# A change to a kernel

A Trainium2 kernel in raw Bass. Each change is traced through the code before it is run; then its result is given, and at the end why.

## The inputs

The reference program's inputs, by name, type and shape:

~~~text
x: float32 [8, 128, 128]
ctx_1024: float32 [8, 128, 128]
mask_Bx1xSxS2_if1: int32 [8, 1, 128, 128]
mask_BxSx1_ff1: float32 [8, 128, 1]
L0_xattn_Wv: float32 [128, 128]
L0_xattn_bv: float32 [128]
L0_xattn_Wk: float32 [128, 128]
L0_xattn_bk: float32 [128]
L0_xattn_Wq: float32 [128, 128]
L0_xattn_bq: float32 [128]
L0_xattn_Wo: float32 [128, 128]
L0_xattn_bo: float32 [128]
L0_xattn_rel_emb: float32 [128, 128]
L0_ffn_clip_x: float32 [1]
L0_ffn_clip_down: float32 [1]
L0_ffn_w_gate: float32 [352, 128]
L0_ffn_w_up: float32 [352, 128]
L0_ffn_w_down: float32 [128, 352]
L1_xattn_wq_w: float32 [128, 128]
L1_xattn_wq_b: float32 [128]
L1_xattn_wk_w: float32 [128, 128]
L1_xattn_wk_b: float32 [128]
L1_xattn_wv_w: float32 [128, 128]
L1_xattn_wv_b: float32 [128]
L1_xattn_wo_w: float32 [128, 128]
L1_xattn_wo_b: float32 [128]
L1_ffn_wqkv: float32 [2, 128, 1536]
L1_ffn_q_scale: float32 [2, 64]
L1_ffn_k_scale: float32 [2, 64]
L1_ffn_wo: float32 [2, 512, 128]
L1_ffn_ln_g: float32 [2, 128]
L1_ffn_ln_b: float32 [2, 128]
L1_ffn_w1: float32 [2, 128, 682]
L1_ffn_b1: float32 [2, 682]
L1_ffn_w2: float32 [2, 341, 128]
L1_ffn_b2: float32 [2, 128]
~~~

## The kernel

This version passes the check below. Parts that the changes do not touch are left out, as marked.

~~~python
from contextlib import ExitStack
import numpy as np
import concourse.bass as bass
from concourse import mybir
F32 = mybir.dt.float32
BF16 = mybir.dt.bfloat16
I32 = mybir.dt.int32
ALU = mybir.AluOpType
ACT = mybir.ActivationFunctionType
AX = mybir.AxisListType
P = 128
NB = 8
T = NB * P
H, D = 16, 8
G, HG = 2, 8
LH, LD = 8, 64
# ... lines 17 to 20 left out
QC = 8
NCH = P // QC
# ... lines 23 to 28 left out
SOFT = 1.0 / float(np.sqrt(np.float32(D)))
C_IDENT, C_SHIFT, C_BAND, C_ROWMASK, C_ROT, C_END = 0, 128, 256, 384, 392, 392 + 256
# ... lines 31 to 33 left out
F_QKV, F_WO, F_W1, F_W2, F_B1, F_B2, F_LN, F_SC, F_END = 0, 1536, 2048, 2730, 3114, 3120, 3248, 3250, 3250 + 128
def cross_attention_pack(wq, wk, wv, wo, bq, bk, bv, bo, rel=None, am=None):
# ... lines 36 to 39 left out
    if rel is not None:
        at = np.clip(np.clip(np.arange(256) - 127, -64, 64) + 64, 0, 127)
        ext = rel[at].T.reshape(G, 64, 256)
# ... lines 43 to 47 left out
def constants():
# ... lines 49 to 53 left out
    c[:, C_ROWMASK:C_ROWMASK + HG] = (np.arange(P)[:, None] % 64) // D == np.arange(HG)[None]
# ... lines 55 to 63 left out
    rot = [8.0 * cos * scale, 8.0 * sin * scale * sign, cos / scale, sin / scale * sign]
    c[:, C_ROT:C_ROT + 256] = np.concatenate(rot, 1)
    return c
def build(nc, x_d, ctxT_d, maskT_d, const_d, l0_d, ffn0_d, l1_d, f_d, out_d):
    with ExitStack() as stack:
        def sb(name, shape, dt=F32):
            return stack.enter_context(nc.sbuf_tensor(name, [P, *shape], dt))
        sems = {}
        def sem(name):
            if name not in sems:
# ... lines 74 to 80 stand in the diff
        const = sb("const", [C_END])
        w_x = sb("w_x", [A_END])
        w_f0 = sb("w_f0", [Q_END])
        w_f = sb("w_f", [2, F_END])
        ident = const[:, C_IDENT:C_IDENT + P]
# ... lines 86 to 93 left out
        blk = sb("blk", [3, HG, NB, P], BF16)
        part = sb("part", [2, T], BF16)
        blk16 = blk[:, :, :, :, :].rearrange("p a b c d -> p (a b c d)")
        RSIZE = RING * 2 * NB * QC * HG
        ring = blk16[:, 0:RSIZE].rearrange("p (r b n q h) -> p r b n q h", r=RING, b=2, n=NB, q=QC)
# ... lines 99 to 105 stand in the diff
        O = sb("O", [NB, P])
        OT = sb("OT", [NB, P])
        high_b = O[:, 0:4, :].rearrange("p n q -> p (n q)").bitcast(BF16)
        maskT = OT[:, :, :].rearrange("p n q -> p (n q)").bitcast(I32)
        rec = sb("rec", [NB, HG])
# ... lines 111 to 118 left out
        V1 = st3[:, :, :, :].rearrange("p k g t -> p (k g t)").bitcast(F32)[:, 0:NB * H * (D + 1)]\
            .rearrange("p (n h d) -> p n h d", n=NB, h=H)
# ... lines 121 to 129 left out
        wtmp = full[:, 2, 0:I0]
# ... lines 131 to 139 left out
        m1 = sb("m1", [2, HG])
        lneg = sb("lneg", [2, LH], BF16)
        tabs = sb("tabs", [2, 2, 2, LD])
# ... lines 143 to 148 left out
        def view(base, at, *shape):
            size = int(np.prod(shape))
            names = "abcd"[:len(shape)]
# ... lines 152 to 157 stand in the diff
        big = PT[:, :]
        HID0 = view(big, 0, 3, T)
        hq = view(big, 3072, 1536).bitcast(BF16).rearrange("p (a b) -> p a b", a=3)
        xq = view(big, 4608, 512).bitcast(BF16)
        silu = view(big, 5120, 2, 512)
        S1 = view(big, 0, 2, T)
        P1 = view(big, 2048, 2, T)
# ... lines 165 to 171 stand in the diff
        SQ = view(blkf, 4096, T)
        T2 = view(blkf, 5120, T)
        QT = view(blkf, 6144, 2, 4, P)
        KT = view(blkf, 7168, 2, 4, P)
        VL = view(blkf, 9216, 3, LH, LD + 1)
        LO = view(blkf, 10776, 2, 512)
        LOT = full[:, 0, 0:512].rearrange("p (a b) -> p a b", a=4)
        hT = full[:, 1, :].rearrange("p (n t) -> p n t", n=NB)
        block = stack.enter_context(nc.Block())
        @block.sync
        def _(sp):
# ... lines 183 to 185 left out
            sp.dma_start(const[:, :], const_d).then_inc(sem("const_in"), 16)
            sp.dma_start(maskT, maskT_d).then_inc(sem("mask_in"), 16)
            sp.dma_start(w_f0[:, :], ffn0_d).then_inc(sem("ffn0_in"), 16)
            sp.dma_start(w_f[:, 0, :], f_d[0]).then_inc(sem("f_in"), 16)
            sp.dma_start(w_f[:, 1, :], f_d[1]).then_inc(sem("f_in"), 16)
            sp.wait_ge(sem("st_set"), 3)
            sp.dma_start(w_x1, l1_d).then_inc(sem("l1_in"), 16)
            for done, lo, hi in ((2, 0, 4), (3, 4, 6), (4, 6, 8)):
                sp.wait_ge(sem("result"), done)
                sp.dma_start(out_d[:, lo:hi, :], Z[:, lo:hi, :]).then_inc(sem("stored"), 16)
            sp.wait_ge(sem("stored"), 48)
        @block.tensor
        def _(pe):
            mm, tr = nc.tensor.matmul, nc.tensor.transpose
            def add(out, l, r, start=False):
                return mm(out, l, r, start=start, stop=False, skip_group_check=True)
            def transpose_norm(k):
                for n in range(NB):
                    pe.wait_ge(sem("y"), NB * k + n + 1)
                    i = tr(ps[:, 6 + n // 4, (n % 4) * P:(n % 4 + 1) * P], Y[:, n, :], ident)
                    if n % 4 == 3:
                        i.then_inc(sem("yT_ps"), 1)
            def project(wx, w, src, g, which):
                for c in range(2):
                    i = mm(ps[:, 2 * which + c, :], wx[:, w + P * g:w + P * (g + 1)],
                           src[:, 512 * c:512 * (c + 1)], start=True, stop=True)
                i.then_inc(sem("proj_ps"), 1)
            def values(a):
                for n in range(NB):
                    i = mm(ps[:, (6, 4)[a] + n // 4, (n % 4) * P:(n % 4 + 1) * P], ctxT[:, P * n:P * (n + 1)],
                           (w_x[:, A_WV:A_WV + P], w_x1[:, B_WV:B_WV + P])[a], start=(n % 4 == 0), stop=True, skip_group_check=True)
                i.then_inc(sem("v_ps"), 1)
            def turn_first_o(h):
                pe.wait_ge(sem("o_norm"), 3 + h)
                pe.wait_ge(sem("proj"), 5)
                for n in range(4 * h, 4 * h + 4):
                    i = tr(ps[:, h, (n % 4) * P:(n % 4 + 1) * P], O[:, n, :], ident)
                i.then_inc(sem("oT_ps"), 1)
# ... lines 224 to 229 left out
            def turn_second_o(h):
                pe.wait_ge(sem("o_norm"), 8 + 4 * h)
# ... lines 232 to 236 left out
            def project_second_o(h):
                pe.wait_ge(sem("oT"), 3 + h)
                for n in range(4 * h, 4 * h + 4):
                    i = mm(ps[:, 7, (n % 4) * P:(n % 4 + 1) * P], OT[:, n, :], w_x1[:, B_WO:B_WO + P],
                           start=(n % 4 == 0), stop=True, skip_group_check=True)
# ... lines 242 to 245 left out
            pe.wait_ge(sem("const_in"), 16)
# ... lines 247 to 254 left out
            def score_chunk(c):
                g, q = c // NCH, (c % NCH) * QC
                if c >= 4:
                    pe.wait_ge(sem("expd"), c - 3)
# ... lines 259 to 261 left out
                elif c == 2:
                    pe.wait_ge(sem("proj"), 4)
                elif c == NCH:
                    pe.wait_ge(sem("st_set"), 3)
                pe.wait_ge(sem("ring"), c + 1)
                bank = ps[:, c % 4, :].rearrange("p (n q h) -> p n q h", q=QC, n=NB)
                add(bank, ident_b[:, :], pen_b[:, :, q:q + QC].rearrange("p n (q o) -> p n q o", o=1)
                    .to_broadcast([P, NB, QC, HG]), start=True)
# ... lines 270 to 272 left out
                for i in range(QC):
# ... lines 274 to 277 left out
            def turn_chunk(c):
# ... lines 279 to 283 left out
                for j in range(4):
                    i = tr(turned_b[:, c % 2, P * j:P * (j + 1)], St_b[:, c % 2, P * j:P * (j + 1)], ident_b[:, :])
                i.then_inc(sem("turned"), 1)
            def shift_chunk(c):
                pe.wait_ge(sem("chunk_max"), c + 1)
                for j in range(4):
# ... lines 290 to 310 stand in the diff
                if c < G * NCH:
                    score_chunk(c)
                if 1 <= c <= G * NCH:
# ... lines 314 to 329 stand in the diff
                    project(w_x1, B_WK, ctxT, 0, 0)
# ... lines 331 to 339 stand in the diff
                for t, r in enumerate(FT0):
                    pe.wait_ge(sem("wq"), 3 * m + t + 1)
                    i = tr(ps[:, 4, 192 * m + 64 * t:192 * m + 64 * t + r // 2].bitcast(BF16),
# ... lines 343 to 345 left out
            for t, r in enumerate(FT0):
                tr(ps[0:r, 5, 64 * t:64 * (t + 1)].bitcast(BF16),
                   wd_i[:, P * t:P * t + r], ident_b[:, :])
            mm(ps[:, 5, 192:192 + P], wsc[:, 6:7].to_broadcast([P, P]), ident, start=True, stop=True).then_inc(sem("wqT_ps"), 1)
            turn_first_o(1)
            project_first_o(1)
            transpose_norm(1)
            def spread_max(k):
                pe.wait_ge(sem("pmax"), k + 1)
                tr(ps[0:1, 5, 0:P], pmax[:, k:k + 1], ident).then_inc(sem("pmaxT"), 1)
                pe.wait_ge(sem("gmax"), k + 1)
                mm(ps[:, 5, P:P + 1], ones[0:1, :], gmax[0:1, k:k + 1], start=True, stop=True).then_inc(sem("spread"), 1)
            pe.wait_ge(sem("wqT"), 6)
            spread_max(0)
            for u in range(6):
# ... lines 361 to 365 left out
                for m in range(2):
                    i = mm(ps[0:r, 2 * (u % 2) + m, :], wqT[:, m, P * t:P * t + r],
# ... lines 368 to 370 left out
            for n in range(NB):
                if n % 4 == 0:
                    pe.wait_ge(sem("hq"), 3 * (n // 4 + 1))
                for t, r in enumerate(FT0):
                    i = mm(ps[:, 6 + n // 4, (n % 4) * P:(n % 4 + 1) * P], hq[0:r, t, P * n:P * (n + 1)],
                           wdT[0:r, t, :], start=(n % 4 == 0 and t == 0), stop=(t == 2), skip_group_check=True)
                if n % 4 == 3:
                    i.then_inc(sem("down_ps"), 1)
            def queries1(h):
                for n in range(4 * h, 4 * h + 4):
                    pe.wait_ge(sem("y"), 2 * NB + n + 1)
                    i = tr(ps[:, 6 + h, (n % 4) * P:(n % 4 + 1) * P], Y[:, n, :], ident)
                i.then_inc(sem("yT_ps"), 1)
                pe.wait_ge(sem("yT"), 5 + h)
                mm(ps[:, 4 + h, :], w_x1[:, B_WQ:B_WQ + P], YT[:, 512 * h:512 * (h + 1)], start=True, stop=True)\
                    .then_inc(sem("proj_ps"), 1)
            def scores1(n, c):
                if n == 0:
                    pe.wait_ge(sem("proj"), 6)
                    pe.wait_ge(sem("key_blocks"), 1)
                else:
                    pe.wait_ge(sem("less_max"), 2 * n - 1 + c)
                if n == 4:
                    pe.wait_ge(sem("proj"), 7)
                for g in range(G):
                    r = 64 * g
                    i = mm(ps[:, 2 * c + g, :].rearrange("p (h k) -> p h k", h=4),
                           full[r:r + 64, 2, P * n:P * (n + 1)], kblk[r:r + 64, 4 * c:4 * c + 4, n, :],
                           start=True, stop=True)
                i.then_inc(sem("scores1"), 1)
            def turn1(u):
                pe.wait_ge(sem("exp1"), u + 1)
                if u == 0:
                    pe.wait_ge(sem("proj"), 7)
                for c in range(2):
                    if u >= 1:
                        pe.wait_ge(sem("pt1"), 2 * (u - 1) + c + 1)
                    for j in range(4):
                        i = tr(ps[:, 4 + c, P * j:P * (j + 1)], S1[:, u % 2, P * (4 * c + j):P * (4 * c + j + 1)], ident)
                    i.then_inc(sem("turned1"), 1)
            def weigh1(u):
# ... lines 412 to 414 left out
                for h in range(HG):
                    g, r = h // 4, 32 * (h % 4)
                    at = (D + 1) * (1 + 2 * (H * n + HG * g + 4 * c + h % 4) - g)
# ... lines 418 to 423 left out
            def turn_back(n):
                pe.wait_ge(sem("o_taken"), n + 1)
                if n >= 1:
                    pe.wait_ge(sem("o_norm"), 4 + n)
# ... lines 428 to 434 left out
            def turn_z(h):
                if h == 0:
                    pe.wait_ge(sem("o_norm"), 9)
# ... lines 438 to 514 left out
            def weigh(i):
                pe.wait_ge(sem("qkv_read"), i + 1)
                for h in range(LH):
# ... lines 518 to 520 left out
                    m = mm(ps[:, 5 + h // 4, 65 * (h % 4):65 * (h % 4 + 1)], P1[:, i % 2, P * h:P * (h + 1)],
                           VL[:, i % 3, s, :], start=(h % 4 == 0), stop=True, skip_group_check=True)
                m.then_inc(sem("lo_ps"), 1)
            def shift_tokens(i, q):
# ... lines 525 to 529 left out
                mm(ps[:, 3, 0:P].rearrange("p (n e) -> p n e", n=2), const[:, C_SHIFT:C_SHIFT + P],
                   Z[:, 2 * j:2 * j + 2, 64:128], start=True, stop=True).then_inc(sem("shift_ps"), 1)
            def turn_norm(i, q):
                j = q % 4
                pe.wait_ge(sem("lexp"), min(i + 1, 2 * NB))
                for n in range(2):
                    pe.wait_ge(sem("y"), 3 * NB + 2 * q + n + 1)
                    t = tr(ps[:, 3, P * n:P * (n + 1)], Y[:, 2 * j + n, :], ident)
                t.then_inc(sem("yT_ps"), 1)
            def hidden(i, q):
# ... lines 540 to 546 left out
                for t, r in enumerate(FT1):
                    for m in range(2):
                        x = mm(ps[0:r, t, 256 * m:256 * (m + 1)], w_f[:, l, F_W1 + HID * m + P * t:F_W1 + HID * m + P * t + r],
                               YT[:, 256 * j:256 * (j + 1)], start=(m == 0), stop=True, skip_group_check=True)
                    x.then_inc(sem("w1_ps"), 1)
            def down(i, q):
# ... lines 553 to 557 left out
                for n in range(2):
                    for t, r in enumerate(FT1):
                        m = mm(ps[:, 7, P * n:P * (n + 1)], HG_[0:r, t, P * (2 * j + n):P * (2 * j + n + 1)],
                               w_f[0:r, l, F_W2 + P * t:F_W2 + P * (t + 1)], start=(n == 0 and t == 0), stop=(t == 2),
                               skip_group_check=True)
                m.then_inc(sem("w2_ps"), 1)
            queries1(0)
            scores1(0, 0)
# ... lines 566 to 576 stand in the diff
                    turn_second_o(0)
# ... lines 578 to 586 stand in the diff
                if n == 6:
                    turn_z(0)
                if 1 <= n <= 4 or n == 7:
                    turn_back(n - 1)
# ... lines 591 to 597 left out
            for i in range(2 * NB):
# ... lines 599 to 621 left out
                if i + 1 < 2 * NB:
                    if i >= 3 and i % 2 == 1:
                        pe.wait_ge(sem("halves"), (i - 3) // 2 + 1)
# ... lines 625 to 633 left out
            pe.wait_ge(sem("halves"), 7)
# ... lines 635 to 639 left out
            pe.wait_ge(sem("halves"), 8)
# ... lines 641 to 644 left out
        def _(dve):
            v = nc.vector
            done = [0]
            def step(i):
                i.then_inc(sem("dve_steps"), 1)
                done[0] += 1
            def settle():
                dve.wait_ge(sem("dve_steps"), done[0])
# ... lines 653 to 663 left out
            def normalise(k, src, dst, name, lo, hi):
# ... lines 665 to 667 left out
                for n in range(lo, hi):
                    v.tensor_scalar(dst[:, n, :], src[:, n, :], mv[:, n, 0:1], rstd[:, n:n + 1],
                                    ALU.subtract, ALU.mult).then_inc(sem(name), 1)
            def newton(x, r, tmp, out):
                step(v.tensor_tensor(tmp[:, 0, :], r, r, ALU.mult))
                settle()
                step(v.scalar_tensor_tensor(tmp[:, 1, :], tmp[:, 0, :], -0.5, x, ALU.mult, ALU.mult))
                settle()
                step(v.scalar_tensor_tensor(out, tmp[:, 1, :], 1.5, r, ALU.add, ALU.mult))
                settle()
            def split_key_step(k):
                if k == 0:
                    step(v.tensor_tensor(rest[:, :], full[:, 1, :], stU[:, 1, :], ALU.subtract))
                elif k == 1:
                    step(v.tensor_copy(stW[:, 1, :], rest[:, :]))
                elif k == 2:
# ... lines 684 to 686 left out
            def split_query_step(k):
                if k == 0:
                    step(v.tensor_copy(high_b, full[:, 3, :]))
                elif k == 1:
                    step(v.tensor_tensor(rest[:, :], full[:, 3, :], high_b, ALU.subtract))
                elif k == 2:
                    step(v.tensor_copy(part1[:, 0, :], rest[:, :]))
                elif k == 3:
# ... lines 695 to 698 left out
            def set_ring(c):
                g, q = c // NCH, (c % NCH) * QC
                src = (part, part1)[g][:, :, :].rearrange("p b (n t o) -> p (b n) t o", n=NB, o=1)[:, :, q:q + QC, :]
                keep = const[:, C_ROWMASK:C_ROWMASK + HG].rearrange("p (x y h) -> p x y h", x=1, y=1)
                v.tensor_tensor(ring[:, c % RING, :, :, :, :].rearrange("p b n q h -> p (b n) q h"),
                                src.to_broadcast([P, 2 * NB, QC, HG]), keep.to_broadcast([P, 2 * NB, QC, HG]),
                                ALU.mult).then_inc(sem("ring"), 1)
# ... lines 706 to 712 stand in the diff
                    if c == 0:
# ... lines 714 to 730 stand in the diff
                x = X[:, 4 * c:4 * c + 4, :]
                v.tensor_tensor(x, ps[:, (2 + c, 7)[a], :].rearrange("p (n e) -> p n e", n=4), x, ALU.add)\
                    .then_inc(sem("res_added"), 1)
                dve.wait_ge(sem("res_added"), 4 * a + c + 1)
            def quantise(src, inv, tmp, out, name=None):
                step(v.tensor_scalar(tmp, src, inv, MAGIC, ALU.mult, ALU.add))
# ... lines 737 to 741 left out
            def quantise_raw(src, inv, tmp, name):
                step(v.tensor_scalar(tmp, src, inv, MAGIC, ALU.mult, ALU.add))
                settle()
                v.tensor_scalar(tmp, tmp, MAGIC - QMAX - 1.0, MAGIC + QMAX, ALU.max, ALU.min).then_inc(sem(name), 1)
            def key_block(h):
                if h == 0:
                    dve.wait_ge(sem("proj"), 5)
                i = v.tensor_scalar(kblk[:, h, :, :], full[:, 0, :].rearrange("p (n t) -> p n t", n=NB),
                                    const[:, C_ROWMASK + h:C_ROWMASK + h + 1], None, ALU.mult)
                if h < HG - 1:
# ... lines 752 to 754 left out
            def quantise_weight(k):
                if k == 0:
                    dve.wait_ge(sem("ffn0_in"), 16)
                r = P if k == 6 else FT0[k % 3]
                src = w_f0[:, Q_WD:Q_WD + I0] if k == 6 else w_f0[0:r, Q_WG + P * k:Q_WG + P * (k + 1)]
                out = wd_i[:, :] if k == 6 else wq_i[0:r, k // 3, k % 3, :]
                tmp = wtmp if k == 6 else wtmp[0:r, 0:P]
                sc, inv = wsc[0:r, k:k + 1], winv[0:r, k:k + 1]
                step(v.tensor_reduce(sc, src, AX.X, ALU.max, apply_absolute_value=True))
                settle()
                step(v.tensor_scalar(sc, sc, 1.0 / QMAX, None, ALU.mult))
                settle()
# ... lines 767 to 773 stand in the diff
            step(v.memset(hmax[:, :], 0.0))
            dve.wait_ge(sem("x_in"), 16)
            norm(0, X, Y, "y")
            dve.wait_ge(sem("const_in"), 16)
            step(v.tensor_copy(ident_b[:, :], ident))
            step(v.tensor_scalar(negid_b[:, :], ident, -1.0, None, ALU.mult))
            v.tensor_copy(band_b[:, :], const[:, C_BAND:C_BAND + P]).then_inc(sem("consts_b"), 1)
# ... lines 781 to 791 left out
            v.tensor_scalar(pen_b[:, :, :].rearrange("p n q -> p (n q)"), maskT, 0, MASKED,
                            ALU.is_equal, ALU.mult).then_inc(sem("penalties"), 1)
# ... lines 794 to 809 left out
            settle()
            step(v.tensor_copy(part[0:64, 0, :], high_b[0:64, :]))
            settle()
            dve.wait_ge(sem("query_high"), 1)
            for c in range(RING - 1):
# ... lines 815 to 822 stand in the diff
                v.tensor_reduce(mneg[:, c % 2, :], turned_b[:, c % 2, :].rearrange("p (j k) -> p j k", j=4),
                                AX.X, ALU.max).then_inc(sem("chunk_max"), 1)
                if c + RING - 1 < G * NCH:
                    if c >= 1:
                        dve.wait_ge(sem("scores"), c)
                    if c + RING - 1 == NCH:
# ... lines 829 to 837 left out
                    split_key_step(c - 8)
                if c == NCH + 1:
                    dve.wait_ge(sem("clip_exp"), 1)
                    step(v.tensor_scalar(sig[:, :], clipe[:, :], 1.0, None, ALU.add))
                    settle()
                    step(v.reciprocal(sig[:, :], sig[:, :]))
                for k in {27: (0,), 28: (1,), 29: (2, 3), 30: (4, 5), 31: (6,)}.get(c, ()):
                    quantise_weight(k)
            step(v.memset(V1[:, :, :, D:D + 1], 1.0))
            take_values(1)
            for h in range(3):
                key_block(h)
            divide(1, 0)
            for h in range(3, 6):
                key_block(h)
            divide(1, 1)
# ... lines 854 to 864 left out
            def activation_scale(k):
# ... lines 866 to 869 left out
                step(v.tensor_scalar(asc[:, k:k + 1], ps[:, 5, P:P + 1], sig[:, k:k + 1], 1.0 / QMAX, ALU.mult, ALU.mult))
                settle()
                step(v.reciprocal(ainv[:, k:k + 1], asc[:, k:k + 1]))
# ... lines 873 to 877 left out
            v.tensor_scalar(gusc[:, :], wsc[:, 0:6], asc[:, 0:1], None, ALU.mult).then_inc(sem("gu_scale"), 1)
            dve.wait_ge(sem("gu_scale"), 1)
            for h in range(6, HG):
                key_block(h)
            for u in range(6):
# ... lines 883 to 885 left out
                v.scalar_tensor_tensor(h, ps[0:r, 2 * (u % 2) + 1, :], gusc[0:r, 3 + t:4 + t], silu[0:r, u % 2, :],
                                       ALU.mult, ALU.mult).then_inc(sem("hid"), 1)
# ... lines 888 to 912 left out
            def divide_batch(n):
# ... lines 914 to 918 left out
                v.tensor_tensor(O[:, n, :].rearrange("p (k x d) -> p x k d", k=2, d=D), o[:, :, :, 0:D],
                                r.rearrange("p x (k o) -> p x k o", o=1).to_broadcast([P, H // 2, 2, D]),
                                ALU.mult).then_inc(sem("o_norm"), 1)
            for u in range(G * NB):
                s = ps[:, 2 * (u % 2):2 * (u % 2) + 2, :].rearrange("p b (h k) -> p (b h) k", k=P)
                dve.wait_ge(sem("scores1"), u + 1)
# ... lines 925 to 941 left out
            def rotate(i):
# ... lines 943 to 946 left out
                if i == 0:
                    dve.wait_ge(sem("tables"), 1)
# ... lines 949 to 963 left out
            def unit_norm(i):
# ... lines 965 to 967 left out
                v.tensor_tensor(r, r, lr[:, :].rearrange("p (h o) -> p h o", o=1).to_broadcast([P, 2 * LH, LD]),
                                ALU.mult).then_inc(sem("rope"), 1)
# ... lines 970 to 975 left out
            def add_output(i):
# ... lines 977 to 980 left out
                v.tensor_tensor(Z[:, n, :], ps[:, 7, 0:P], Z[:, n, :], ALU.add).then_inc(sem("z"), 1)
            def divide_output(i):
# ... lines 983 to 988 left out
                v.tensor_tensor(LO[:, i % 2, :].rearrange("p (h b d) -> p b h d", b=2, h=4), o[:, :, :, 0:LD],
                                lrec[:, :].rearrange("p (b h o) -> p b h o", b=2, h=4).to_broadcast([P, 2, 4, LD]),
                                ALU.mult).then_inc(sem("lo_norm"), 1)
            def gate(q):
                l, j = divmod(q, 4)
                for t, r in enumerate(FT1):
                    dve.wait_ge(sem("gelu"), 3 * q + t + 1)
                    v.scalar_tensor_tensor(HG_[0:r, t, 256 * j:256 * (j + 1)], ps[0:r, t, 0:256],
                                           w_f[0:r, l, F_B1 + t:F_B1 + t + 1], gelu[0:r, (3 * q + t) % 4, :],
                                           ALU.add, ALU.mult).then_inc(sem("ghid"), 1)
# ... lines 999 to 1005 left out
            def quarter_moments(q):
                dve.wait_ge(sem("halves"), q + 1)
# ... lines 1008 to 1049 left out
        def _(act):
            a = nc.scalar.activation
            done = [0]
            def step(i):
                i.then_inc(sem("act_steps"), 1)
                done[0] += 1
# ... lines 1056 to 1061 left out
            def norm_root(k):
                if k == 0:
                    lo, hi = 0, NB
                elif k < 7:
# ... lines 1066 to 1070 left out
            def take_projection(k, w, slot, bank, bias, first=None):
# ... lines 1072 to 1075 left out
                a(full[:, slot, :], src, ACT.Identity, bias=w[:, bias:bias + 1]).then_inc(sem("proj"), 1)
# ... lines 1077 to 1081 left out
            def take_output(k, c):
                act.wait_ge(sem("oT_ps"), 2 * k + c + 1)
                a(OT[:, 4 * c:4 * c + 4, :], ps[:, (c, 7)[k], :].rearrange("p (n e) -> p n e", n=4), ACT.Copy)\
# ... lines 1085 to 1090 left out
            a(relX[0:64], relU[0:64], ACT.Copy).then_inc(sem("lower"), 1)
# ... lines 1092 to 1096 left out
            a(high_b, ps[:, 2:4, :].rearrange("p b c -> p (b c)"), ACT.Identity,
              bias=w_x[:, A_BQK:A_BQK + 1]).then_inc(sem("proj"), 1)
            act.wait_ge(sem("proj"), 2)
            a(part[64:128, 1, :], high_b[64:128, :], ACT.Copy).then_inc(sem("query_high"), 1)
# ... lines 1101 to 1107 stand in the diff
                    a(clipe[:, :], w_f0[:, Q_CLIP:Q_CLIP + 2], ACT.Exp, scale=-1.0).then_inc(sem("clip_exp"), 1)
                if i < G * NCH:
                    act.wait_ge(sem("scores"), i + 1)
                    if i >= 2:
                        act.wait_ge(sem("turned"), i - 1)
                    a(St_b[:, i % 2, :], ps[:, i % 4, :], ACT.Copy).then_inc(sem("st_copied"), 1)
# ... lines 1114 to 1124 stand in the diff
                a(wqT[:, m, :], ps[:, 4, 192 * m:192 * m + I0 // 2].bitcast(BF16), ACT.Copy).then_inc(sem("wqT"), 1)
            take_output(0, 1)
            norm_root(1)
            act.wait_ge(sem("wqT_ps"), 2)
            for t, r in enumerate(FT0):
                a(wdT[0:r, t, :], ps[0:r, 5, 64 * t:64 * (t + 1)].bitcast(BF16), ACT.Copy).then_inc(sem("wqT"), 1)
            norm_root(2)
            a(sdrow[:, :], ps[:, 5, 192:192 + P], ACT.Copy).then_inc(sem("wqT"), 1)
# ... lines 1133 to 1151 left out
            for c in range(2):
# ... lines 1153 to 1156 left out
                a(full[:, 2, 512 * c:512 * (c + 1)], ps[:, 4 + c, :], ACT.Identity, bias=w_x1[:, B_BQK:B_BQK + 1])\
                    .then_inc(sem("proj"), 1)
            def take_turned_z(h):
                act.wait_ge(sem("zT_ps"), h + 1)
                z = ps[:, 7, :].rearrange("p (n t) -> p n t", n=4)
                step(a(hT[0:64, 4 * h:4 * h + 4, :], z[0:64], ACT.Copy))
                a(hT[64:128, 4 * h:4 * h + 4, 1:P], z[64:128, :, 0:P - 1], ACT.Copy).then_inc(sem("zT"), 1)
            def take_next_z(q):
# ... lines 1165 to 1167 left out
                step(a(hT[0:64, 2 * j:2 * j + 2, :], z[0:64], ACT.Copy))
                a(hT[64:128, 2 * j:2 * j + 2, 1:P], z[64:128, :, 0:P - 1], ACT.Copy).then_inc(sem("zT"), 1)
# ... lines 1170 to 1182 left out
            def take_turned_o(i):
# ... lines 1184 to 1186 left out
                a(LOT, ps[:, 7, :].rearrange("p (j t) -> p j t", j=4), ACT.Copy).then_inc(sem("loT"), 1)
            def take_turned_qk(i):
# ... lines 1189 to 1192 left out
                a(KT[:, i % 2, :, :], ps[:, 6, :].rearrange("p (j k) -> p j k", j=4), ACT.Copy).then_inc(sem("kT"), 1)
# ... lines 1194 to 1198 left out
            def take_turned_p(i):
                for c in range(2):
# ... lines 1201 to 1203 left out
                    a(P1[:, i % 2, 512 * c:512 * (c + 1)], ps[:, 5 + c, :], ACT.Copy).then_inc(sem("p_turned"), 1)
# ... lines 1205 to 1208 left out
            def take_shifted_half(q):
# ... lines 1210 to 1212 left out
                a(O[:, 2 * j:2 * j + 2, 64:128], ps[:, 3, 0:P].rearrange("p (n e) -> p n e", n=2), ACT.Copy)\
                    .then_inc(sem("halves"), 1)
            def take_quarter_norm(q):
                l, j = divmod(q, 4)
                act.wait_ge(sem("yT_ps"), 7 + q)
                a(YT[:, 256 * j:256 * (j + 1)], ps[:, 3, 0:256], ACT.Identity, bias=w_f[:, l, F_LN + 1:F_LN + 2],
                  scale=w_f[:, l, F_LN:F_LN + 1]).then_inc(sem("yT"), 1)
            def take_gelu(q):
                l = q // 4
                for t, r in enumerate(FT1):
# ... lines 1223 to 1226 left out
                    a(gelu[0:r, u % 4, :], ps[0:r, t, 256:512], ACT.Gelu,
                      bias=w_f[0:r, l, F_B1 + 3 + t:F_B1 + 4 + t]).then_inc(sem("gelu"), 1)
            def take_batch(n):
# ... lines 1230 to 1232 left out
                a(OU[:, n % 2, :], ps[:, 6, 0:2 * P], ACT.Copy).then_inc(sem("o_taken"), 1)
            U = G * NB
            for u in range(U + 1):
                if u >= 1:
                    w = u - 1
                    for c in range(2):
# ... lines 1239 to 1241 left out
                        a(P1[:, w % 2, 512 * c:512 * (c + 1)], ps[:, 4 + c, :], ACT.Copy).then_inc(sem("pt1"), 1)
# ... lines 1243 to 1303 left out
            take_quarter_norm(7)
            take_gelu(7)
        @block.gpsimd
# ... lines 1307 to 1312 stand in the diff
            pool.wait_ge(sem("l0_in"), 16)
            pool.wait_ge(sem("scores"), NCH + 2)
            add_bias(0, w_x[:, A_BO:A_BO + P], NB)
            pool.wait_ge(sem("f_in"), 32)
            pool.wait_ge(sem("const_in"), 16)
            rot = const[:, C_ROT:C_ROT + 256].rearrange("p (s c j) -> p c s j", s=2, c=2)
            for l in range(2):
                sc = w_f[:, l, F_SC:F_SC + P].rearrange("p (s j) -> p s j", s=2)
                g_.tensor_tensor(tabs[:, l, 0, :, :], rot[:, 0], sc, ALU.mult).then_inc(sem("pool_steps"), 1)
                for k in (0, 32):
                    i = g_.tensor_tensor(tabs[:, l, 1, :, k:k + 32], rot[:, 1, :, k:k + 32], sc[:, :, 32 - k:64 - k], ALU.mult)
                    i.then_inc(sem("tables") if l == 1 and k == 32 else sem("pool_steps"), 1)
            pool.wait_ge(sem("key_blocks"), 1)
            g_.memset(VPAD, 0.0).then_inc(sem("rows_zeroed"), 1)
            pool.wait_ge(sem("rows_zeroed"), 1)
            pool.wait_ge(sem("v"), 2)
            g_.tensor_copy(VPAD[:, D + 1:].rearrange("p (r c) -> p r c", c=2 * (D + 1))[:, :, 0:D + 1],
                           V1.rearrange("p n h d -> p (n h) d")).then_inc(sem("v_rows"), 1)
            pool.wait_ge(sem("l1_in"), 16)
            add_bias(1, w_x1[:, B_BO:B_BO + P], 3 * NB)
            pool.wait_ge(sem("bias_added"), 2)
            g_.memset(hT[64:128, :, 0:1], 0.0).then_inc(sem("h_zeroed"), 1)
            pool.wait_ge(sem("h_zeroed"), 1)
            pool.wait_ge(sem("scores1"), G * NB)
            g_.memset(VL[:, :, :, LD:LD + 1], 1.0).then_inc(sem("local_zeroed"), 1)
            bias_row = lambda t: t.rearrange("p (o e) -> p o e", o=1).to_broadcast([P, 2, P])
            for q in range(8):
                l, j = divmod(q, 4)
                z, x = Z[:, 2 * j:2 * j + 2, :], X[:, 2 * j:2 * j + 2, :]
                pool.wait_ge(sem("halves"), q + 1)
                i = g_.tensor_tensor(z, z, bias_row(w_f[:, l, F_B2:F_B2 + P]), ALU.add)
                if l == 1:
                    i.then_inc(sem("z_bias1"), 1)
                    pool.wait_ge(sem("z_bias1"), j + 1)
                    i = g_.tensor_tensor(z, z, x, ALU.add)
                i.then_inc(sem("z_bias"), 1)
def kernel(**inputs):
# ... lines 1350 to 1369 left out
    arrays = {
        "x": c(i["x"].transpose(1, 0, 2)), "ctxT": c(i["ctx_1024"].transpose(2, 0, 1).reshape(P, T)),
        "maskT": c(i["mask_Bx1xSxS2_if1"][:, 0].transpose(2, 0, 1).reshape(P, T)),
        "const": constants(), "l0": l0, "ffn0": ffn0, "l1": l1, "f": c(np.stack(f)),
# ... lines 1374 to 1381 left out
~~~

## The check

Each version is built for the chip and then run in the instruction-level simulator with its race detector on. The run must end, and the outputs must be finite and agree with the reference within bounds. A version can fail by a data race, a semaphore race, a deadlock, NaN or inf, wrong values, a read of memory that it has not written, or a refusal by the build. The simulator fills memory that was never written with NaN and refuses most reads of bytes that still belong to an earlier tile. The race detector takes semaphore waits and drains, with what follows from them, as order. Queue order serves between TensorE's matmuls and transposes, except in the row-tile case below; on another engine it does not order a compute instruction's write after an earlier compute instruction's read, whatever the distance. It also counts as data races, when nothing orders them, two engines on one PSUM bank and 32-partition quadrant, reads included; two matmuls from different row tiles of one tiling mode into one bank and quadrant; and two Pool instructions in which different Q7 cores both read or both write the same 16 partitions, the cores being counted from each operand's start partition. A wait on an engine's compute instruction covers its earlier compute instructions. Most reads of SBUF or PSUM bytes last written under another tensor's name are refused, padding included.

## Change 1, to the kernel above

~~~diff
--- before.py
+++ after.py
@@ -74,7 +74,7 @@
                 sems[name] = stack.enter_context(nc.semaphore(name))
             return sems[name]
         X = sb("X", [NB, P])
-        Z = sb("Z", [NB, P])
+        zv = sb("zv", [D + 1 + 2 * NB * H * (D + 1)])
         Y = sb("Y", [NB, P])
         ctxT = sb("ctxT", [T])
         YT = sb("YT", [T])
@@ -99,7 +99,6 @@
         part1 = blk16[:, RSIZE:RSIZE + 2 * T].rearrange("p (b t) -> p b t", b=2)
         full = sb("full", [2 * G, T])
         rest = sb("rest", [T])
-        V = sb("V", [NB, H, D + 1])
         St = sb("St", [2, 512])
         PT = sb("PT", [HG * NB * P])
         mneg = sb("mneg", [2, 4], BF16)
@@ -152,6 +151,8 @@
             v = base[:, at:at + size]
             return v if len(shape) == 1 else v.rearrange(f"p ({' '.join(names)}) -> p {' '.join(names)}",
                                                          **dict(zip(names, shape)))
+        Z = view(zv[:, :], 0, NB, P)
+        VP0 = zv[:, :]
         ps = stack.enter_context(nc.psum_tensor("ps", [P, 8, 512], F32))
         St_b = St[:, :, 0:256].bitcast(BF16)
         turned_b = ps[:, 4:6, 0:256].bitcast(BF16)
@@ -165,7 +166,9 @@
         HG_ = view(big, 4096, 3, T)
         gelu = view(big, 7168, 4, 256)
         blkf = blk[:, :, :, :, :].rearrange("p a b c d -> p (a b c d)").bitcast(F32)
+        OA = full[:, 3, :].rearrange("p (j c) -> p j c", j=2)
         OU = full[:, 3, 0:512].rearrange("p (j c) -> p j c", j=2)
+        PA = (view(blkf, 4096, HG, NB, P), view(big, 0, HG, NB, P))
         VPAD = view(blkf, 0, D + 1 + 2 * NB * H * (D + 1))
         kblk = view(blkf, 4096, HG, NB, P)
         R = view(blkf, 0, 2, T)
@@ -290,21 +293,26 @@
                     i = add(ps[:, c % 4, P * j:P * (j + 1)],
                             mneg[:, c % 2, j:j + 1].to_broadcast([P, P]), negid_b[:, :])
                 i.then_inc(sem("shifted"), 1)
-            def weigh_values(w, n, q, r):
-                g = w // 2
+            def weigh_values(g, n):
                 if n == 0:
-                    pe.wait_ge(sem("expd"), NCH * g + (q + r) // QC)
-                if n % 4 == 0 and w == 2:
+                    pe.wait_ge(sem("expd"), NCH * (g + 1))
+                if n == 0 and g == 0:
+                    pe.wait_ge(sem("v"), 1)
+                    pe.wait_ge(sem("value_ones"), 1)
+                if n % 4 == 0 and g == 1:
                     pe.wait_ge(sem("o_norm"), n // 4 + 1)
-                if n == 0 and w == 0:
-                    pe.wait_ge(sem("v"), 1)
-                pt = PT[:, :].rearrange("p (h n q) -> p h n q", h=HG, n=NB)
-                o = ps[q:q + r, 6 + n // 4, 0:288].rearrange("p (n h d) -> p n h d", n=4, h=HG)
                 for h in range(HG):
-                    i = mm(o[:, n % 4, h, :], pt[:, h, n, q:q + r], V[:, n, HG * g + h, :],
-                           start=(n % 4 == 0 and h == 0), stop=True, skip_group_check=True)
+                    r = 32 * (h // 2)
+                    at = (D + 1) * (1 + 2 * (H * n + HG * g + h) - h % 2)
+                    i = mm(ps[r:r + 2 * (D + 1), 6 + n // 4, P * (n % 4):P * (n % 4 + 1)], VP0[:, at:at + 2 * (D + 1)],
+                           PA[g][:, h, n, :], start=(n % 4 == 0 and h % 2 == 0), stop=True, skip_group_check=True)
                 if n % 4 == 3:
                     i.then_inc(sem("o_ps"), 1)
+            def turn_outputs_back(g, c):
+                pe.wait_ge(sem("oa_taken"), 2 * g + c + 1)
+                for k in range(4):
+                    i = tr(ps[:, 6 + c, P * k:P * (k + 1)], OA[:, c, P * k:P * (k + 1)], ident)
+                i.then_inc(sem("oa_back"), 1)
             pe.wait_ge(sem("consts_b"), 1)
             pe.wait_ge(sem("penalties"), 1)
             for c in range(G * NCH + 2):
@@ -314,16 +322,10 @@
                     turn_chunk(c - 1)
                 if c >= 2:
                     shift_chunk(c - 2)
-                if 10 <= c < 18:
-                    weigh_values(0, c - 10, 0, 64)
-                elif 18 <= c < 26:
-                    weigh_values(1, c - 18, 64, 64)
-                elif 26 <= c < 30:
-                    for n in range(2 * (c - 26), 2 * (c - 26) + 2):
-                        weigh_values(2, n, 0, 64)
-                elif 30 <= c:
-                    for n in range(2 * (c - 30), 2 * (c - 30) + 2):
-                        weigh_values(3, n, 64, 32)
+                if 18 <= c < 26:
+                    weigh_values(0, c - 18)
+                if c in (23, 27):
+                    turn_outputs_back(0, (c - 23) // 4)
                 if c == G * NCH:
                     pe.wait_ge(sem("l1_in"), 16)
                     pe.wait_ge(sem("expd"), G * NCH - 2)
@@ -331,9 +333,11 @@
             pe.wait_ge(sem("chunk_max"), G * NCH)
             values(1)
             for n in range(NB):
-                weigh_values(3, n, 96, 32)
+                weigh_values(1, n)
                 if n == 5:
-                    turn_first_o(0)
+                    turn_outputs_back(1, 0)
+            turn_outputs_back(1, 1)
+            turn_first_o(0)
             project_first_o(0)
             pe.wait_ge(sem("v"), 2)
             for m in range(2):
@@ -566,11 +570,11 @@
             scores1(0, 1)
             queries1(1)
             for n in range(NB):
+                if n + 1 < NB:
+                    scores1(n + 1, 0)
                 turn1(2 * n)
                 if n >= 6:
                     turn_back(n - 2)
-                if n + 1 < NB:
-                    scores1(n + 1, 0)
                 if n >= 1:
                     weigh1(2 * n - 1)
                 if n == 5:
@@ -578,9 +582,9 @@
                 if n == 7:
                     pe.wait_ge(sem("f_in"), 32)
                     qkv(0)
-                turn1(2 * n + 1)
                 if n + 1 < NB:
                     scores1(n + 1, 1)
+                turn1(2 * n + 1)
                 weigh1(2 * n)
                 if n == 5:
                     project_second_o(0)
@@ -706,7 +710,8 @@
             def take_values(a):
                 dve.wait_ge(sem("v_ps"), a + 1)
                 for c in range(2):
-                    i = v.tensor_tensor((V, V1)[a][:, 4 * c:4 * c + 4, :, 0:D],
+                    rows = VP0[:, D + 1:].rearrange("p (n h d) -> p n h d", n=NB, h=H)
+                    i = v.tensor_tensor((rows, V1)[a][:, 4 * c:4 * c + 4, :, 0:D],
                                         ps[:, (6, 4)[a] + c, :].rearrange("p (n h d) -> p n h d", n=4, h=H),
                                         (w_x[:, A_BV:A_BV + P], w_x1[:, B_BV:B_BV + P])[a].rearrange("p (o h d) -> p o h d", o=1, h=H)
                                         .to_broadcast([P, 4, H, D]), ALU.add)
@@ -714,17 +719,24 @@
                         step(i)
                 i.then_inc(sem("v"), 1)
             def divide(g, c):
-                dve.wait_ge(sem("o_ps"), (3, 9)[g] + c)
-                o = ps[:, 6 + c, 0:288].rearrange("p (n h d) -> p n h d", n=4, h=HG)
+                dve.wait_ge(sem("oa_back"), 2 * g + c + 1)
+                o = ps[:, 6 + c, :].rearrange("p (x r) -> p x r", r=32)[:, :, 0:2 * (D + 1)]\
+                    .rearrange("p x (k d) -> p x k d", k=2)
                 r = rec[:, 4 * c:4 * c + 4, :]
-                step(v.reciprocal(r, o[:, :, :, D]))
+                halves = r.rearrange("p n (j k) -> p (n j) k", k=2)
+                step(v.reciprocal(halves, o[:, :, :, D]))
                 settle()
                 step(v.tensor_tensor(r, r, w_x[:, A_AM + 4 * c:A_AM + 4 * c + 4].rearrange("p (n o) -> p n o", o=1)
                                      .to_broadcast([P, 4, HG]), ALU.mult))
                 settle()
-                v.tensor_tensor(O[:, 4 * c:4 * c + 4, 64 * g:64 * (g + 1)].rearrange("p n (h d) -> p n h d", h=HG),
-                                o[:, :, :, 0:D], r.rearrange("p n (h o) -> p n h o", o=1).to_broadcast([P, 4, HG, D]),
-                                ALU.mult).then_inc(sem("o_norm"), 1)
+                for k in range(2):
+                    out = O[:, 4 * c:4 * c + 4, 64 * g:64 * (g + 1)].rearrange("p n (j k d) -> p n j k d", k=2, d=D)
+                    i = v.tensor_tensor(out[:, :, :, k, :], o[:, :, k, 0:D].rearrange("p (n j) d -> p n j d", n=4),
+                                        halves[:, :, k:k + 1].rearrange("p (n j) o -> p n j o", n=4).to_broadcast([P, 4, 4, D]),
+                                        ALU.mult)
+                    if k == 0:
+                        step(i)
+                i.then_inc(sem("o_norm"), 1)
             def add_projection(a, c):
                 dve.wait_ge(sem("bias_added"), a + 1)
                 dve.wait_ge(sem("wo_ps"), 2 * a + c + 1)
@@ -767,7 +779,6 @@
                 step(v.reciprocal(inv, sc))
                 settle()
                 quantise(src, inv, tmp, out, "wq")
-            step(v.memset(V[:, :, :, D:D + 1], 1.0))
             step(v.memset(ones[:, :], 1.0))
             step(v.memset(less_magic[:, :], -MAGIC))
             step(v.memset(wsc[:, :], 1.0))
@@ -815,8 +826,8 @@
                 set_ring(c)
             take_values(0)
             for c in range(G * NCH):
-                if c in (NCH + 6, NCH + 9):
-                    divide(0, (c - NCH - 6) // 3)
+                if c in (NCH + 8, NCH + 12):
+                    divide(0, (c - NCH - 8) // 4)
                 dve.wait_ge(sem("turned"), c + 1)
                 if c >= 2:
                     dve.wait_ge(sem("shifted"), c - 1)
@@ -1101,7 +1112,9 @@
             a(stX[0:64, 0, :], stU[0:64, 0, :], ACT.Copy).then_inc(sem("lower"), 1)
             take_projection(2, w_x, 1, 4, A_BQK + 3, stU[:, 1, :])
             take_projection(3, w_x, 3, 2, A_BQK + 1)
-            pt = PT[:, :].rearrange("p (h n q) -> p h n q", h=HG, n=NB)
+            def take_outputs(g, c):
+                act.wait_ge(sem("o_ps"), 2 * g + c + 1)
+                a(OA[:, c, :], ps[:, 6 + c, :], ACT.Copy).then_inc(sem("oa_taken"), 1)
             for i in range(G * NCH + 2):
                 if i == 8:
                     act.wait_ge(sem("ffn0_in"), 16)
@@ -1114,11 +1127,13 @@
                 if i >= 2:
                     c, q = i - 2, (i - 2) % NCH * QC
                     act.wait_ge(sem("shifted"), c + 1)
-                    if c >= NCH and c % (NCH // 2) == 0:
-                        act.wait_ge(sem("o_ps"), 2 * (c // (NCH // 2)) - 2)
-                    a(pt[:, :, :, q:q + QC], ps[:, c % 4, :].rearrange("p (n q h) -> p h n q", q=QC, n=NB),
+                    a(PA[c // NCH][:, :, :, q:q + QC], ps[:, c % 4, :].rearrange("p (n q h) -> p h n q", q=QC, n=NB),
                       ACT.Exp, scale=SOFT).then_inc(sem("expd"), 1)
+                if i in (22, 26):
+                    take_outputs(0, (i - 22) // 4)
             take_projection(4, w_x1, 0, 0, B_BQK + 1)
+            take_outputs(1, 0)
+            take_outputs(1, 1)
             take_output(0, 0)
             act.wait_ge(sem("wqT_ps"), 1)
             for m in range(2):
@@ -1307,6 +1322,10 @@
         def _(pool):
             g_ = nc.gpsimd
             row = lambda t: t.rearrange("p (o e) -> p o e", o=1).to_broadcast([P, NB, P])
+            g_.memset(VP0, 0.0).then_inc(sem("values_zeroed"), 1)
+            pool.wait_ge(sem("values_zeroed"), 1)
+            g_.memset(VP0[:, D + 1:].rearrange("p (r c) -> p r c", c=2 * (D + 1))[:, :, D:D + 1], 1.0)\
+                .then_inc(sem("value_ones"), 1)
             def add_bias(k, bo, y):
                 pool.wait_ge(sem("y"), y)
                 g_.tensor_tensor(X[:, :, :], X[:, :, :], row(bo), ALU.add).then_inc(sem("bias_added"), 1)
~~~

### Trace

1. The hunks, in order.
- `Z` is replaced by `zv`, 9 + 2·8·16·9 = 2313 fp32.
- `V` is removed.
- `Z` becomes a view of `zv[0:1024]`; `VP0` is all of `zv`.
- `OA` is `full[:, 3, :]` as [2, 512]; `PA[0]` is `blkf[4096:12288]`, `PA[1]` is `PT`.
- `weigh_values(g, n)` takes `VP0` as stationary and `PA[g]` as moving, banks 6 and 7, with a new wait on `value_ones`; new `turn_outputs_back` (`oa_taken`, `oa_back`).
- PE loop: group 0 weighed at c = 18..25, turned back at c = 23 and 27.
- PE tail: group 1 weighed and turned back; `turn_first_o(0)` later.
- Two hunks move `scores1(n + 1, ·)` ahead of `turn1`.
- `take_values(0)` writes `rows`, a view of `VP0`.
- `divide` waits on `oa_back` and uses a new layout.
- The DVE memset of ones in `V` is removed.
- `divide(0, ·)` moves to c = 24 and 28.
- ACT: new `take_outputs`; `Exp` writes `PA`; an `o_ps` wait is removed; tail calls added.
- Pool: two memsets on `VP0` (`values_zeroed`, `value_ones`).

2. Space. Removed: 4096 B (`Z`) and 8·16·9·4 = 4608 B (`V`). Added: 9252 B. Growth is 548 B; the total cannot be formed because sizes are left out.

3. Layout of `VP0`. `VP0[:, 9:]` has 2304 elements, so `rows` has d = 18. Row k = 16n + head starts at 9 + 18k: eight values, a one at offset 8, nine zeros. For n = 0, g = 0, h = 0, `at` = 9: slice 9:27 is values, one, zeros. For h = 1, `at` = 9·(1 + 2 − 1) = 18: slice 18:36 is the zeros of row 0, then row 1. The last case n = 7, g = 1, h = 7 has k = 127, `at` = 9·254 = 2286, end 2304, within 2313. The indexing is consistent.

4. Who writes `VP0`, and in what order? There are three writers.
- Pool: `g_.memset(VP0, 0.0).then_inc(sem("values_zeroed"), 1)`, all 2313 columns.
- Pool: the ones memset, behind `pool.wait_ge(sem("values_zeroed"), 1)`, so those two are ordered.
- DVE: `take_values(0)` writes `rows[:, 4c:4c+4, :, 0:D]`, columns 9..16, 27..34 and so on, which the zero memset also covers.

Is the DVE write ordered after the zero memset? `take_values` holds one wait, `dve.wait_ge(sem("v_ps"), a + 1)`. `v_ps` comes from PE's `values(0)`. PE meets a Pool semaphore of this change only at `pe.wait_ge(sem("value_ones"), 1)` in `weigh_values(0, 0)`, at c = 18, directly after `pe.wait_ge(sem("v"), 1)`, so after the DVE write itself.

5. Could a chain through another semaphore supply the order? `values_zeroed` and `value_ones` are new names, so the unchanged left-out lines cannot wait on them. The diff has exactly one wait for each: Pool on the first, PE at c = 18 on the second. The Pool block is printed from its start, and its next increment is `bias_added`, behind `pool.wait_ge(sem("scores"), NCH + 2)`, value 18. `scores` 18 needs `ring` 18, from `set_ring(17)` in the DVE chunk loop, which follows `take_values(0)`. No Pool signal can therefore reach DVE before that write. The Trainium skill's "Trainium Architecture — The Big Picture" states that engines run independently and synchronise only through semaphores. Pool's zero memset and DVE's `tensor_tensor` write the same SBUF bytes with nothing between them: a write-write race. The removed `memset(V...)` ran on DVE and touched only column D, so this overlap is new.

6. Accumulation. h = 0, 2, 4, 6 write partitions 0, 32, 64, 96 (18 each); the odd head adds onto the same region. The Trainium skill's "PSUM — Partial Sum Buffer" says a first matmul clears the written-bits of the bank on the quadrants it writes, and later matmuls overwrite where the bit is clear. At n = 0 each even h clears its quadrant. At n = 1..3 the columns 128n.. have clear bits, so the even head overwrites and the odd head adds. At n = 4 bank 7 repeats this. All have K = 128, so these are column tiles, not row tiles. The sums come out right.

7. `take_outputs` copies all 128 partitions of the bank, including 18..31 of each quadrant. `values(0)` wrote banks 6 and 7 in full (4 × 128 columns each), and for g = 1 the back-transposes did. Those bytes are written and finite, and `divide` takes only `0:18` of each 32.

8. Bank hand-over for group 0. Bank 6: DVE read ends at `v` 1; PE writes c = 18..21, `o_ps` 1; ACT reads at i = 22, `oa_taken` 1; PE transposes at c = 23, `oa_back` 1; DVE divides at c = 24, `o_norm` 1; `weigh_values(1, 0)` waits `o_norm` 1. Bank 7: `o_ps` 2 at c = 25, ACT i = 26, PE c = 27, DVE c = 28, `o_norm` 2 awaited at n = 4. Each hand-over has its wait.

9. Cycles. PE c = 18 needs `expd` 16, ACT i = 17, which needs `shifted` 16 from PE c = 17. PE c = 23 needs ACT i = 22, which needs `scores` 23 and `o_ps` 1, both issued by c = 22. DVE c = 24 needs PE c = 23, whose `shift_chunk(21)` needs only DVE c = 21. In the tail, `oa_taken` 3 follows `take_projection(4, ...)`, fed by the projection at c = 32; `o_norm` 3 follows `oa_back` 3. Every printed wait points backwards.

10. Aliases. `PA[0]` shares bytes with `kblk`; `key_block(0)` waits `proj` 5, which follows a PE projection later than the last `PA[0]` read at c = 25. Whether `ring` and `part1` end below bf16 offset 8192 depends on `RING`, which is left out. `OA` overwrites `full[:, 3]`, read by `split_query_step` 0 and 1; their call sites are left out. The second fill of `OA[:, 0]` waits `o_ps` 3, later on PE than the transposes of c = 23. With separate buffers per group, the removed `o_ps` wait guarded a reuse that no longer exists. The first write of `Z` is left out.

11. `divide`. `o` is [16, 2, 9] with x = 4n + j and head 2j + k; `halves` is `rec` in the same order; `out[:, :, :, k, :]` is [4, 4, 8] at column 16j + 8k. One PSUM input per instruction. `o_norm` rides on the later of the two writes and still rises once per call, giving 3 and 4 for `turn_first_o`.

12. Reordered `scores1`. `scores1(n + 1, 0)` waits `less_max` 2n + 1 and `scores1(n + 1, 1)` waits 2n + 2, as before; these guard banks 0..3, while `turn1` uses 4 and 5. A cycle would need `less_max` of unit u to depend on `turn1(u)` or, in the first hunk, on `turn_back(n - 2)`, whereas `turn1(u)` waits on `exp1` u + 1; the DVE lines are left out.

13. Weighing. The unordered pair of step 5 exists on every schedule, since the detector counts waits and not timing, and it is met at `take_values(0)`, before the chunk loop and before any item left open in steps 10 and 12. Only a build refusal over the 548 B could come earlier, and nothing printed points to one. The forecast is a data race on `zv` between Pool's zero memset and DVE's value write.

Verdict before the run: it fails with a data race (chance of passing: 4 in 100).

### Result

The version failed with a data race.

~~~text
RaceCondition: Single-core race (core 0)
WRITE(zv) without proper synchronization with prior op WRITE(zv) which is Pool instruction #5, but this WRITE is only synchronized with Pool instructions through #4.
Prior Instruction I-6535 :  PL Memset out=[dt.float32@zv_set:[[2313, 128], [1, 2313]]] mode=Const constant=0  update:S[values_zeroed]++1
Current Instruction I-4199 : DVE TensorTensor wait:S[v_ps]>=1 out=[dt.float32@zv_set+9:[[2313, 128], [18, 64], [1, 8]]] in=[dt.float32@ps_set+3072:[[4096, 128], [1, 512]], dt.float32@w_x_set+768:[[1548, 128], [0, 4], [1, 128]]] op=AluOpType.add  update:S[dve_steps]++1
~~~

## Trying a fix

Steps 4 and 5 found this: Pool instruction #5 is the zero memset of zv, and the DVE TensorTensor is the write in take_values(0), which waits only for v_ps 1. The repair has to supply DVE's missing wait for values_zeroed before that write.

~~~diff
--- before.py
+++ after.py
@@ -709,4 +709,6 @@
                                 ALU.mult).then_inc(sem("ring"), 1)
             def take_values(a):
+                if a == 0:
+                    dve.wait_ge(sem("values_zeroed"), 1)
                 dve.wait_ge(sem("v_ps"), a + 1)
                 for c in range(2):
~~~

The zero memset opens the Pool block with no wait ahead of it, so the new DVE wait closes the race and cannot form a cycle. The ones memset touches only offset 8 of each row, beside the DVE values, and PE waits for it. No space is added. What remains is what the first fault may hide: the left-out value of RING, the left-out call sites of split_query_step, the first write of Z and the reordered scores1. Chance of passing: 80 in 100.

The patched version passed the check.

The run confirms that DVE's wait on `values_zeroed` orders the two writes and that nothing behind them fails the check; it was not run on a chip. The patch cures the fault. It gives up only the freedom of DVE's first value write to overlap the zero memset. The same wait could stand directly before the call `take_values(0)`, without the test on `a`.

## Why change 1 failed

The deciding rule comes from the Trainium skill's "Trainium Architecture — The Big Picture": engines run in parallel and are ordered only by semaphores. In the kernel before the change DVE wrote `V`, which Pool never touched, so no order between the two engines was needed there.

A chip is exposed too: zeros that landed after the DVE write would erase values without an error. The memset heads Pool's stream while DVE waits for loads and matmuls, so it likely finishes first in most executions (not run).

The trace in hindsight. Steps 4 and 5 decided it, and what they say of the pair that raced holds. Step 4's count of three writers is false, being short: `Z` is now a view of `zv[0:1024]`, so the later writes to `Z` (among them `add_output` on DVE and the bias loop on Pool) reach the same bytes. This does not change the pair that raced. Step 5 places `set_ring(17)` in the chunk loop, which rests on the left-out `RING`; its conclusion does not need that, since PE reaches `scores` 18 only after its wait for `chunk_max` 15, which DVE signals inside the chunk loop, after `take_values(0)`. The runs settle step 2: the 548 B of growth built. Steps 10 and 12 rested on left-out lines (`RING`, the `split_query_step` call sites, the first write of `Z`, the `less_max` lines). The patched version keeps `PA`, `OA`, `Z` and the reordered `scores1` as the change wrote them and passes, so none of these doubts was a fault under this check.

To carry over. When a change moves the initialising memset of a buffer to another engine, list every writer of those bytes, not only the readers, and find for each the order that puts it after the memset's completion, by a wait of its own or through a chain of waits. A wait placed on the final consumer does not order the fill against the zeroing.
